# A change to a kernel

A Trainium2 kernel in raw Bass. Each change is traced through the code before it is run; then its result is given, and at the end why.

## The inputs

The reference program's inputs, by name, type and shape:

~~~text
L0_attn_x: float32 [4, 1024, 128]
L0_attn_w_q: float32 [128, 128]
L0_attn_w_k: float32 [128, 128]
L0_attn_w_v: float32 [128, 128]
L0_ffn_wg: float32 [128, 8]
L0_ffn_W: float32 [8, 128, 128]
L0_ffn_b: float32 [8, 128]
L1_attn_Wu: float32 [128, 128]
L1_attn_bu: float32 [128]
L1_attn_Wv: float32 [128, 128]
L1_attn_bv: float32 [128]
L1_attn_W1: float32 [64, 64]
L1_attn_b1: float32 [64]
L1_attn_W2: float32 [64, 64]
L1_attn_b2: float32 [64]
L1_attn_W3: float32 [64, 128]
L1_attn_b3: float32 [128]
L1_attn_Wo: float32 [128, 128]
L1_attn_bo: float32 [128]
L1_ffn_Wg: float32 [128, 8]
L1_ffn_W1: float32 [8, 128, 256]
L1_ffn_b1: float32 [8, 256]
L1_ffn_W2: float32 [8, 256, 128]
L1_ffn_b2: float32 [8, 128]
~~~

## The kernel

This version passes the check below. Parts that the changes do not touch are left out, as marked.

~~~python
from contextlib import ExitStack
import numpy as np
import concourse.bass as bass
from concourse import mybir
F32 = mybir.dt.float32
BF16 = mybir.dt.bfloat16
I32 = mybir.dt.int32
ALU = mybir.AluOpType
ACT = mybir.ActivationFunctionType
X = mybir.AxisListType.X
P = 128
D = 128
B, L = 4, 1024
T = B * L
NT = T // P
J = L // P
E = 8
CAP = T // E
H1 = 256
ROWW = D + 1
SLOTS0 = E * CAP
TILES0 = SLOTS0 // P
UNROLL = 8
HT = NT // 2
# ... lines 25 to 27 left out
FAR = 65536.0
FO = 64
KS = (0, 4, 2, 10, 1, 9, 5, 13)
NC = len(KS)
NFFT = 2 * L
RC = float(np.sqrt(0.5))
TC = float(np.cos(np.pi / 8))
TAU = float(np.tan(np.pi / 8))
HALF = 2
W = (B // HALF) * D
VGW = D + E
SCALE = float(D) ** -0.5
CONST = {}
# ... lines 41 to 48 left out
NCONST = _const_columns()
# ... lines 50 to 78 left out
def rope_tables():
    theta = np.float32(10000.0 ** (-2.0 * (np.arange(D // 2) - 1.0) / D))
    ang = np.arange(L, dtype=np.float32)[:, None] * theta.astype(np.float32)[None, :]
    ang = ang.astype(np.float64)
    co = np.repeat(np.cos(ang), 2, axis=1).T
    si = np.repeat(np.sin(ang), 2, axis=1).T * np.where(np.arange(D) % 2, -1.0, 1.0)[:, None]
    return np.ascontiguousarray(np.stack([co, si], 1).reshape(P, -1), np.float32)
def position_table():
    pos = np.arange(L, dtype=np.float32)[:, None]
    div = np.exp(np.arange(0, FO, 2, dtype=np.float32) * np.float32(-(np.log(np.float32(10000.0)) / np.float32(FO))),
                 dtype=np.float64).astype(np.float32)
    ang = (pos * div.astype(np.float32)).astype(np.float32).astype(np.float64)
    pe = np.zeros((L, FO), np.float32)
    pe[:, 0::2] = np.sin(ang)
    pe[:, 1::2] = np.cos(ang)
    return np.ascontiguousarray(pe.T)
def constants():
    c = np.zeros((P, NCONST), np.float32)
    p = np.arange(P)
    put = lambda name, v: c.__setitem__((slice(None), slice(*CONST[name])), np.broadcast_to(v, (P, CONST[name][1] - CONST[name][0])))
    put("ident", np.eye(P))
    put("before", (p[:, None] < p[None, :]))
    put("mask", np.where(p[None, :] > p[:, None], -1e38, 0.0))
    e = np.arange(E)
    put("rank", E - e)
    put("e_cap", e * CAP)
    put("carry", np.tile(np.arange(NT) > 0, E))
    put("carry_half", np.tile(np.arange(HT) > 0, E))
    t = np.arange(L, dtype=np.float32).reshape(J, P).T
    put("decay", 0.5 * np.exp(np.float32(-0.01) * t))
    put("minus_half", -0.5)
    put("tile_no", np.arange(TILES1H))
    token = np.arange(T).reshape(NT, P).T
    c = c.view(np.int32)
    for name, v in (("token", token), ("token2", 2 * token), ("token2b", 2 * token + 1)):
        c[:, slice(*CONST[name])] = v
    return c.view(np.float32)
R0_REL, R0_OH, R0_CUM = 2, 6, 11
R1_AT, R1_STEPS = 15, 30
R1_REL, R1_M2, R1_OH, R1_CUM = 2, 7, 12, 18
def routing_step(h, step):
    return R1_AT + R1_STEPS * h + step
RAD_F = 22
N_L1W = E + 4
FILT_AT = (0, 2)
FILT_RADIX_AT, FILT_DFT_AT = 6, 9
SPLIT_AT = 12
GATES_AT = (24, 25, 29)
NORM_AT = {23: [(0, 0), (0, 1)], 24: [(1, 0), (1, 1)], 27: [(2, 0)], 28: [(2, 1)]}
COUNTS_AT = 27
PARTS = (slice(0, 96), slice(32, 64), slice(64, 96), slice(64, 96))
MOE0_FROM = 8
GROUP = CAP // P
ADD_BEFORE_MAX = {22: (4, 8), 23: (12, 16), 25: (20, 24), 29: (24, 28), 31: (28, 30)}
ADD_BEHIND_ROW = {21: (0, 4), 22: (8, 12), 24: (16, 20)}
ROUTING_BEFORE_MAX = {26: 6, 28: 8}
ROUTING_BEHIND_ROW = {26: 6, 27: 10, 28: R1_STEPS}
W_RING = 6
RING_PAIRS = W_RING // 2
W_COLS = H1 + 2 + 3 * D
B1_AT, W2_AT, B2_AT = H1, H1 + 2, H1 + 2 + 2 * D
PAIRS1 = TILES1 // 2
RING = (16, 15)
LAYER_TURNS = 16 * TILES0 // RING[0]
def turn(l, n):
    return 16 * (n // RING[l] + 1) + l * LAYER_TURNS
def projections_at(n):
    at = {1: [(0, 1)]}
    for b in range(1, B):
        at[J * b - 4] = [(b, 0)]
        at[J * b - 2] = [(b, 1)]
    return at.get(n, [])
def gates_at(n):
    return n in GATES_AT
def expert0_at(n):
    return [n - MOE0_FROM] if 0 <= n - MOE0_FROM < E else []
BV_AT, BU_AT, BO_AT = 0, D, 2 * D
NBIAS = 3 * D
PRELUDE = -3
VU_ORDER = (0, 1, 2, 3, 8, 9, 10, 11, 4, 5, 12, 13, 6, 7, 14, 15)
FORWARD_AT, INVERSE_AT, BACK_AT = (None, 4), (0, 8), (14, 21)
RADIX_FIRST = 10
RADIX_AT = {0: 6, 1: 6, 2: 5, 3: 5, 4: 1, 5: 1, 6: 1, 7: 1}
RADIX_AT.update({r: 5 if r in (8, 9, 10, 14, 15, 16) else 4 for r in range(8, 21)})
SUM_AT, SUM_PIECES = 26, 4
SCATTER_IN_PRELUDE, SCATTER_PIECES = 12, 2
NORM_IN_SCATTER = (4, 12)
FIRST_INV_MATS = {3: (0, 1), 5: (2, 3), 14: (4, 5, 6, 7)}
INV_MATS_AFTER, FW_MATS_AFTER = 24, 16
BACK_A_AFTER = 58
ISSUES_APART = 2
ISSUES_APART_IN_ROUNDS = 2
def conv_at(r):
    if r == PRELUDE:
        vu = [("vu", k) for k in range(len(VU_ORDER))]
        return (vu[:5] + [("t", 2 * B - 2), ("t", 2 * B - 1)] + vu[5:8] + [("g", B - 1)] + vu[8:12] + [("rc", 2)] + vu[12:]
                + [("fw", c) for c in range(NC)])
    if FORWARD_AT[1] <= r < FORWARD_AT[1] + NC // 2:
        return [("fw", NC + 2 * (r - FORWARD_AT[1]) + u) for u in range(2)]
    for h in range(HALF):
        at = INVERSE_AT[h]
        if at <= r < at + NC // 2:
            return [("inv", NC * h + 2 * (r - at) + u) for u in range(2)]
        k = r - BACK_AT[h]
        if 0 <= k <= 4:
            return ([("yt", 4 * h + k)] if k < 4 else []) + ([("wo", 4 * h + k - 1)] if k else [])
    return []
def two_layer_kernel(nc, x_in, cst_in, rope_in, fw_in, iv_in, pe_in, wqk_in, wvg_in, w0_in, b0_in,
                     fsmall_in, wv_in, wu_in, wg1_in, bvuo_in, wo_in,
                      w12_in, out):
    ctx = ExitStack()
    with ctx:
        def sb(name, shape, dt=F32):
            return ctx.enter_context(nc.sbuf_tensor(name, shape, dt))
        def ps(name, shape):
            return ctx.enter_context(nc.psum_tensor(name, shape, F32))
        def sem(name):
            return ctx.enter_context(nc.semaphore(name))
        slots0 = nc.dram_tensor("slots0", (SLOTS0, ROWW), F32, kind="Internal").ap()
        slots1 = nc.dram_tensor("slots1", (SLOTS1, ROWW), F32, kind="Internal").ap()
        moe0 = nc.dram_tensor("moe0", (T, D), F32, kind="Internal").ap()
        moe1 = nc.dram_tensor("moe1", (2 * T, D), F32, kind="Internal").ap()
        xres = sb("xres", [P, NT, D])
        row = sb("row", [P, NT, ROWW])
        xT = sb("xT", [P, T])
        cst = sb("cst", [P, NCONST])
        identb = sb("identb", [P, P], BF16)
        beforeb = sb("beforeb", [P, P], BF16)
        maskb = sb("maskb", [P, P], BF16)
        onesb = sb("onesb", [P, P], BF16)
        w0 = sb("w0", [P, E, D])
        bias = sb("bias", [P, NBIAS])
        biasb = sb("biasb", [P, NBIAS], BF16)
        pickb = sb("pickb", [P, P], BF16)
# ... lines 213 to 255 left out
        WORK = 17408
        work = sb("work", [P, WORK])
        place = [0]
        def part(n, shape=None, **kw):
            a = work[:, place[0]:place[0] + n]
            place[0] += n
            assert place[0] <= WORK
            return a.rearrange(shape, **kw) if shape else a
# ... lines 264 to 303 left out
        S = [ps(f"psS{n}", [P, 2, 512]) for n in range(2)]
        TP = [ps(f"psT{n}", [P, 512]) for n in range(2)]
        O = [ps(f"psO{n}", [P, 512]) for n in range(2)]
        SB = [S[0][:, 0, :], S[0][:, 1, :], S[1][:, 0, :], S[1][:, 1, :]]
        def col(name, shape=None, **kw):
            a = cst[:, CONST[name][0]:CONST[name][1]]
            return a.rearrange(shape, **kw) if shape else a
        def table(k, half=None):
            a = tables[:, k, :, :].rearrange("p e i -> p (e i)")
            return (a if half is None else a[:, 0:E * HT]).rearrange("p (e i) -> p e i", e=E)
        def logits(half=None):
            a = lg[:, :, :].rearrange("p e i -> p (e i)")
            return (a if half is None else a[:, E * HT * half:E * HT * (half + 1)]).rearrange("p (e i) -> p e i", e=E)
        def one_hots(half=None):
            a = ohb[:, :, :].rearrange("p e i -> p (e i)")
            return a if half is None else a[:, 0:E * HT]
        REL, SCORE, EXPL, OH1, OH2, CUM = range(6)
        def ei(a):
            return a[:, :, :].rearrange("p e i -> p i e")
        def flat(a):
            return a[:, :, :].rearrange("p e i -> p (e i)")
        def over_e(a, n=NT):
            return a[:, 0:n].unsqueeze(1).to_broadcast([P, E, n])
        def over_i(name, n=NT):
            return col(name).unsqueeze(2).to_broadcast([P, E, n])
# ... lines 329 to 380 left out
        pt_full = sem("pt_full")
        pt_act = sem("pt_act")
        pt_dve = sem("pt_dve")
        o_full = sem("o_full")
        rrec_done = sem("rrec_done")
        o_done = sem("o_done")
        xs_loaded = [sem(f"xs_loaded{m}") for m in range(RING[0])]
        sent_back = [sem(f"sent_back{m}") for m in range(RING[0])]
        e_t = [sem(f"e_t{l}") for l in range(2)]
        e_xT = [sem(f"e_xT{l}") for l in range(2)]
        e_y = [sem(f"e_y{l}") for l in range(2)]
        e_ys = [sem(f"e_ys{l}") for l in range(2)]
        e_w = sem("e_w")
        e_h = sem("e_h")
        e_ha = sem("e_ha")
        y0_loaded = [sem(f"y0_loaded{g}") for g in range(B)]
        y0_used = sem("y0_used")
        uvg_full = sem("uvg_full")
        uv_taken = sem("uv_taken")
        g_full = sem("g_full")
        lg1_done = sem("lg1_done")
        slot1_ready = sem("slot1_ready")
        expert_ready = sem("expert_ready")
        sent1 = [sem(f"sent1_{n}") for n in range(3)]
        ids2_done = sem("ids2_done")
        rad = sem("rad")
        x_full = sem("x_full")
        pmul = sem("pmul")
        x_free = sem("x_free")
        y_ready = sem("y_ready")
        b_full = sem("b_full")
        b_free = sem("b_free")
        conv_done = sem("conv_done")
        yt_full = sem("yt_full")
        yt_free = sem("yt_free")
        wo_full = sem("wo_full")
        wo_done = sem("wo_done")
        back_a_loaded = [sem(f"back_a_loaded{b}") for b in range(2)]
        back_loaded = [sem(f"back_loaded{n}") for n in range(NT // 8)]
        gated2 = sem("gated2")
        sums_a = sem("sums_a")
        out_a = sem("out_a")
        out_ready = sem("out_ready")
        stored = sem("stored")
        issued = sem("issued")
        T_USES, O_USES = [], []
        for n in range(NT):
            T_USES += [("p", n, c) for c in range((n % J + 4) // 4)]
            if n == FILT_RADIX_AT - 1:
                T_USES += [("h", 0), ("h", 1)]
            if n in (FILT_DFT_AT, FILT_DFT_AT + 1):
                T_USES += [("f", 2 * (n - FILT_DFT_AT) + u) for u in range(2)]
            if n:
                O_USES.append(("o", n - 1))
            T_USES += [("x", e) for e in expert0_at(n)]
            O_USES += [("y", e) for e in expert0_at(n - 1)]
            if gates_at(n):
                g = GATES_AT.index(n)
                T_USES += [("t", 2 * g), ("t", 2 * g + 1)]
                O_USES.append(("g", g))
            if n == COUNTS_AT:
                O_USES.append(("c", 1))
        O_USES.append(("o", NT - 1))
        T_AT = {use: u for u, use in enumerate(T_USES)}
        O_AT = {use: u for u, use in enumerate(O_USES)}
        SECOND = [n for n in range(NT) if n % J >= 4]
        def t_bank(*use):
            return TP[T_AT[use] % 2]
        def o_bank(*use):
            return O[O_AT[use] % 2]
        def pt_full_at(n, c):
            return sum(use[0] == "p" for use in T_USES[:T_AT[("p", n, c)] + 1])
        def wait_emptied(eng, uses, u):
            if u < 2:
                return
            kind, n, *c = uses[u - 2]
            if kind == "p":
                eng.wait_ge(*((pt_dve, SECOND.index(n) + 1) if c[0] else (pt_act, n + 1)))
            elif kind == "c":
                eng.wait_ge(rt, routing_step(n - 1, R1_CUM))
            else:
                if kind == "t":
                    n += 2 * B
                if kind == "h":
                    n = 4 * n + 3
                eng.wait_ge({"h": filt_v_done, "x": e_xT[0], "f": fs_free, "t": tr_free, "g": lg1_done, "o": o_done, "y": e_ys[0]}[kind], n + 1)
        C_USES = [use for r in range(PRELUDE, PAIRS1) for use in conv_at(r)]
        C_AT = {use: u for u, use in enumerate(C_USES)}
        def c_bank(*use):
            return SB[C_AT[use] % 4]
        def wait_c_emptied(eng, *use):
            if C_AT[use] < 4:
                return
            kind, n = C_USES[C_AT[use] - 4]
            if kind == "rc":
                eng.wait_ge(rt, routing_step(n - 1, R1_CUM))
            else:
                done = {"vu": uv_taken, "t": tr_free, "g": lg1_done, "fw": x_free, "inv": b_free, "yt": yt_free, "wo": wo_done}
                eng.wait_ge(done[kind], n + 1 + (2 * B if kind == "t" else 0))
        S_USES = [("pr", 0), ("pr", 1), ("s", 0)]
        for n in range(NT):
            for b, h in projections_at(n):
                S_USES += [("pr", 4 * b + 2 * h + u) for u in range(2)]
            if n + 1 < NT:
                S_USES.append(("s", n + 1))
            if n in FILT_AT:
                S_USES.append(("f", FILT_AT.index(n)))
        LAST_S, seen = {}, {}
        for use in S_USES:
# ... lines 490 to 492 left out
        def wait_sent_back(eng, l, n):
            eng.wait_ge(sent_back[n % RING[l]], turn(l, n))
        def radix_forward(eng, steps, count, v, a, pm_, ej_, uv_):
            tt, stt = eng.tensor_tensor, eng.scalar_tensor_tensor
            def did(ins):
                ins.then_inc(steps, 1)
                count[0] += 1
                return count[0]
            def after(step):
                eng.wait_ge(steps, step)
# ... lines 503 to 570 left out
            def fill_slots(l, dst, n):
                for i in range(0, n, 8):
                    sp.dma_start(dst[i * P:(i + 8) * P, :].rearrange("(i p) w -> p i w", p=P),
                                 xs[:, :, :]).then_inc(slots_filled[l], 16)
# ... lines 575 to 583 left out
            def load_rows(l, src, n):
                m = n % RING[l]
                if n >= RING[l]:
                    wait_sent_back(sp, l, n - RING[l])
                sp.dma_start(row_slots[l][m], src[n * P:(n + 1) * P, :]).then_inc(xs_loaded[m], 16)
# ... lines 589 to 606 left out
            def wait_sent1(h):
                for s, n in zip(sent1, (HT // 2, HT // 2, HT)):
                    sp.wait_ge(s, 16 * n * (h + 1))
            def load_mats(c, src):
                sp.dma_start(mats[:, c, :, :], src[:, c * 4 * P:(c + 1) * 4 * P]).then_inc(mats_loaded[c], 16)
            def inverse_mats(h, c):
                sp.wait_ge(x_full, NC * h + c + 1)
                load_mats(c, iv_in)
# ... lines 615 to 648 left out
        def _(pool):
# ... lines 650 to 655 left out
            pool.tensor_copy(ids, col("token").bitcast(I32)).then_inc(ids_done, 1)
            def inverse_std(k, a=0, n=J):
                g = slice(J * (k % B) + a, J * (k % B) + a + n)
                pool.wait_ge(aggr_done, J * k + a + n)
                pool.tensor_scalar(veps[:, g], mv[:, g, 1], 1e-5, None, ALU.add).then_inc(veps_done, n)
                pool.wait_ge(veps_done, J * k + a + n)
                pool.tensor_tensor(rstd[:, g], veps[:, g], col("minus_half")[:, 0:n], ALU.pow).then_inc(rstd_done, n)
            n_issued = [0]
            def after_issue(apart=ISSUES_APART):
                n_issued[0] += 1
                if n_issued[0] % apart == 0:
                    pool.wait_ge(issued, n_issued[0])
            def dispatch(h, k, i):
                i += HT * h
                pool.indirect_dma_start(slots1[:, :], bass.IndirectOffsetOnAxis(ap=(slot1, slot2)[k][:, i:i + 1], axis=0),
                                        row[:, i, :], None, bounds_check=SLOTS1 - 1, oob_is_err=False,
                                        engine_sem=issued).then_inc(sent1[2 if k else i % HT // 8], 16)
                after_issue(ISSUES_APART_IN_ROUNDS if h else ISSUES_APART)
            def second_ids(h, g):
                at = slice(HT * h + 8 * g, HT * h + 8 * g + 8)
                pool.wait_ge(sent1[g], 16 * HT // 2 * (h + 1))
                pool.tensor_copy(ids[:, at], col("token2b").bitcast(I32)[:, at]).then_inc(ids_done, 1)
            def scatter_rows(dst, slots, bound, done):
                for i in range(NT):
                    pool.indirect_dma_start(dst[:, :], bass.IndirectOffsetOnAxis(ap=slots[:, i:i + 1], axis=0),
                                            row[:, i, :], None, bounds_check=bound, oob_is_err=False,
                                            engine_sem=issued).then_inc(done, 16)
                    after_issue()
            def send_back(l, n, dst, bound):
                m = n % RING[l]
                pool.wait_ge(e_ys[l], n // 2 + 1 if l else n // GROUP + 1)
                pool.wait_ge(xs_loaded[m], turn(l, n))
                pool.indirect_dma_start(
                    dst[:, :], bass.IndirectOffsetOnAxis(ap=row_slots[l][m][:, D:ROWW].bitcast(I32), axis=0),
                    ys[:, n % UNROLL, :], None, bounds_check=bound, oob_is_err=False,
                    engine_sem=issued).then_inc(sent_back[m], 16)
                after_issue(ISSUES_APART_IN_ROUNDS if l else ISSUES_APART)
            for g in range(B):
                inverse_std(g)
            pool.wait_ge(xn_done, NT)
            pool.wait_ge(ids_done, 1)
            pool.wait_ge(slots_filled[0], 16 * TILES0 // 8)
            pool.wait_ge(slot0_ready, 1)
            scatter_rows(slots0, slot0, SLOTS0 - 1, sent0)
            pool.wait_ge(moe0_filled, 16 * NT // 8)
            for k in range(TILES0):
                send_back(0, k, moe0, T - 1)
            pool.wait_ge(sent0, 16 * NT)
            pool.tensor_copy(ids, col("token2").bitcast(I32)).then_inc(ids_done, 1)
            for g in range(B - 1):
                tiles = slice(J * g, J * g + J)
                inverse_std(B + g)
                pool.wait_ge(rstd_done, J * (B + g + 1))
                pool.tensor_tensor(nbias[:, tiles], mv[:, tiles, 0], rstd[:, tiles], ALU.mult).then_inc(neg_done, 1)
                pool.wait_ge(neg_done, g + 1)
                pool.tensor_scalar(nbias[:, tiles], nbias[:, tiles], -1.0, None, ALU.mult).then_inc(nbias_done, 1)
            pool.wait_ge(ids_done, 2)
            pool.wait_ge(xn_done, NT + NT // 2)
            pool.wait_ge(slots_filled[1], 16 * TILES1 // 8)
            pool.wait_ge(slot1_ready, 2)
            for i in range(HT):
                if i in NORM_IN_SCATTER:
                    inverse_std(2 * B - 1, J // 2 * NORM_IN_SCATTER.index(i), J // 2)
                dispatch(0, 0, i)
            for g in range(2):
                second_ids(0, g)
            pool.wait_ge(ids_done, 4)
            for i in range(HT):
                dispatch(0, 1, i)
            second_half = [(0, i) for i in range(HT)] + [(1, i) for i in range(HT)]
            def dispatch_second(j):
                k, i = second_half[j]
                if k and i == 0:
                    for g in range(2):
                        second_ids(1, g)
                    pool.wait_ge(ids_done, 6)
                dispatch(1, k, i)
            pool.wait_ge(xn_done, 2 * NT)
            pool.wait_ge(slot1_ready, 4)
            for j in range(SCATTER_IN_PRELUDE):
                dispatch_second(j)
            for p in range(PAIRS1):
                for n in (2 * p, 2 * p + 1):
                    send_back(1, n, moe1, 2 * T - 1)
                for j in range(SCATTER_PIECES):
                    at = SCATTER_IN_PRELUDE + SCATTER_PIECES * p + j
                    if at < 2 * HT:
                        dispatch_second(at)
        @block.scalar
        def _(act):
            act.dma_start(fw_small[0:FO + 1, :], fsmall_in).then_inc(filt_loaded, 16)
            act.dma_start(pe_sb[0:FO, :], pe_in).then_inc(filt_loaded, 16)
            act.wait_ge(cst_loaded, 16)
            for o, name in ((identb, "ident"), (beforeb, "before"), (maskb, "mask")):
                act.activation(o[:, :], col(name), ACT.Copy).then_inc(casts_done, 1)
            def take_transposes(k0):
                for u in range(2):
                    act.wait_ge(tr_full, k0 + u + 1)
                    act.activation(xT[:, 512 * ((k0 + u) % 8):512 * ((k0 + u) % 8) + 512], TP[u][:, :],
                                   ACT.Copy).then_inc(tr_free, 1)
            def take_values(g):
                take_transposes(2 * g)
                for u in range(4):
                    n = 4 * g + u
                    i = 2 * n
                    act.wait_ge(vg_full, n + 1)
                    pv = O[n % 2][:, 0:2 * VGW].rearrange("p (i w) -> p i w", w=VGW)
                    act.activation(vsb[:, i:i + 2, :], pv[:, :, 0:D], ACT.Copy)
                    act.activation(lg[:, :, i:i + 2].rearrange("p e i -> p i e"), pv[:, :, D:VGW],
                                   ACT.Copy).then_inc(vg_free, 1)
            def filter_layer(k):
                act.wait_ge(f_full, k + 1)
                act.activation(hx[0:FO, :], S[0][0:FO, :, :].rearrange("p a m -> p (a m)"), ACT.Identity,
                               bias=(f1b, f2b)[k], scale=(1.0, 0.5)[k]).then_inc(f_act, 1)
                act.wait_ge(f_act, 3 * k + 1)
                act.activation(ht[0:FO, :], hx[0:FO, :], ACT.Square, scale=float(np.sqrt(0.044715))).then_inc(f_act, 1)
            def filter_tanh(k):
                act.wait_ge(f_dve, 2 * k + 1)
                act.activation(hg[0:FO, :], ht[0:FO, :], ACT.Tanh, scale=float(np.sqrt(2 / np.pi))).then_inc(f_act, 1)
# ... lines 775 to 778 left out
            def filter_values():
                act.wait_ge(f_full, 3)
                for j in range(J):
                    act.activation(filt_v[:, j, :], t_bank("h", j // 4)[:, (j % 4) * D:(j % 4) * D + D], ACT.Copy,
                                   scale=col("decay")[:, j:j + 1]).then_inc(filt_v_done, 1)
            def filter_spectrum(u):
                act.wait_ge(fs_full, u + 1)
                act.activation(hspec[:, 2 * u:2 * u + 2, :, :].rearrange("p c a d -> p (c a d)"),
                               t_bank("f", u)[:, :], ACT.Copy).then_inc(fs_free, 1)
            def filter_class0():
                act.wait_ge(fs_free, 4)
                for a in range(2):
                    act.activation(hspec0[:, a, :, :], hspec[:, 0, a, :].unsqueeze(1).to_broadcast([P, 2, D]),
                                   ACT.Copy).then_inc(hspec_done, 1)
                act.wait_ge(hspec_done, 2)
                act.activation(hspec0[0:1, 1, :, :], hspec0[0:1, 1, :, :], ACT.Copy, scale=0.0).then_inc(hspec_done, 1)
                act.activation(hspec0[0:1, 0, 1, :], hspec[0:1, 0, 1, :], ACT.Copy).then_inc(hspec_done, 1)
            def split_bias(k):
                act.wait_ge(bias_loaded, 16)
                if k:
                    act.wait_ge(split_sub, k)
                act.activation(biasb[PARTS[k], :], bias[PARTS[k], :], ACT.Copy).then_inc(split_done, 1)
            def exp_rows(n):
                i = n % J
                act.wait_ge(bias_done, n + 1)
                if n >= 2:
                    act.wait_ge(pt_full, pt_full_at(n - 2, (i - 2) % J // 4))
                act.activation(prob[n % 2][:, 0:(i + 1) * P],
                               S[n % 2][:, :, :].rearrange("p a m -> p (a m)")[:, 0:(i + 1) * P], ACT.Exp,
                               bias=negmax[:, n:n + 1], scale=SCALE,
                               accum_out=rsum[:, n:n + 1]).then_inc(exp_done, 1)
            def take_pt(n):
                act.wait_ge(pt_full, pt_full_at(n, 0))
                if n >= 2:
                    act.wait_ge(o_full, n - 1)
                k = min(4, n % J + 1)
                act.activation(pT[n % 2][:, 0:k, :].rearrange("p j q -> p (j q)"), t_bank("p", n, 0)[:, 0:k * P],
                               ACT.Copy).then_inc(pt_act, 1)
            def norm_rows(g, part):
                act.wait_ge(nbias_done, g + 1)
                for i in range(J * g + 4 * part, J * g + 4 * part + 4):
                    act.activation(row[:, i, 0:D], xres[:, i, :], ACT.Identity, bias=nbias[:, i:i + 1],
                                   scale=rstd[:, i:i + 1]).then_inc(xn_done, 1)
            def take_transposed(u, bank):
                act.wait_ge(tr_full, 2 * B + u + 1)
                act.activation(xT[:, 512 * u:512 * u + 512], bank[:, :], ACT.Copy).then_inc(tr_free, 1)
            def take_gates(g, bank):
                act.wait_ge(g_full, g + 1)
                act.activation(ei(logits(g // 2))[:, J * (g % 2):J * (g % 2) + J, :],
                               bank[:, 0:J * E].rearrange("p (i e) -> p i e", e=E), ACT.Copy).then_inc(lg1_done, 1)
            def routing_exp(h):
                act.wait_ge(rt, routing_step(h, R1_REL))
                act.activation(flat(table(EXPL, h)), flat(table(REL, h)), ACT.Exp).then_inc(rt_exp, 1)
            def second_exp(h):
                act.wait_ge(rt, routing_step(h, R1_M2))
                act.activation(em2[:, 0:HT], m2[:, 0:HT], ACT.Exp).then_inc(rt_exp, 1)
            def copy_weights(p):
                act.wait_ge(expert_ready, 1 + 2 * p // TILES1H)
                if p >= RING_PAIRS:
                    act.wait_ge(e_ys[1], p - RING_PAIRS + 1)
                for t in range(2):
                    n = 2 * p + t
                    e = act.value_load(expert[0:1, n:n + 1], min_val=0, max_val=E - 1)
                    act.activation(pair_w[p % RING_PAIRS][:, t, :],
                                   w12[:, bass.ds(e, 1), :].rearrange("p e h -> p (e h)"), ACT.Copy).then_inc(e_w, 1)
            exp_rows(0)
            for n in range(NT):
                take_pt(n)
                if n + 1 < NT:
                    exp_rows(n + 1)
                if n in FILT_AT:
                    act.wait_ge(filt_loaded, 32)
                    filter_layer(FILT_AT.index(n))
                if n - 1 in FILT_AT:
                    filter_tanh(FILT_AT.index(n - 1))
                if n == FILT_RADIX_AT - 1:
                    filter_values()
                if n in (FILT_DFT_AT, FILT_DFT_AT + 1):
                    for u in range(2):
                        filter_spectrum(2 * (n - FILT_DFT_AT) + u)
                if n == FILT_DFT_AT + 2:
                    filter_class0()
                if 0 <= n - SPLIT_AT < 2 * len(PARTS) and (n - SPLIT_AT) % 2 == 0:
                    split_bias((n - SPLIT_AT) // 2)
                for g, part in NORM_AT.get(n, []):
                    norm_rows(g, part)
                if gates_at(n):
                    g = GATES_AT.index(n)
                    for u in (2 * g, 2 * g + 1):
                        take_transposed(u, t_bank("t", u))
                    take_gates(g, o_bank("g", g))
                if n == COUNTS_AT - 1:
                    routing_exp(0)
                if n == COUNTS_AT:
                    second_exp(0)
                for e in expert0_at(n):
                    act.wait_ge(e_t[0], e + 1)
                    if e >= 2:
                        act.wait_ge(e_y[0], e - 1)
                    act.activation(xsT0[e % 2], t_bank("x", e)[:, :], ACT.Copy).then_inc(e_xT[0], 1)
            def take_projection(u):
                act.wait_ge(uvg_full, u + 1)
                if u == 8:
                    act.wait_ge(y0_used, NT)
                unit = VU_ORDER[u]
                q = unit % 8
                b, j = divmod(4 * q, J)
                o = vv[b // 2][:, j:j + 4, (b % 2) * D:(b % 2 + 1) * D] if unit < 8 else uu[:, 4 * q:4 * q + 4, :]
                act.activation(o, c_bank("vu", u).rearrange("p (t d) -> p t d", d=D), ACT.Copy).then_inc(uv_taken, 1)
            def take_inverse(v):
                act.wait_ge(b_full, v + 1)
                act.activation(spec[v // NC][:, v % NC, :, :].rearrange("p a w -> p (a w)"),
                               c_bank("inv", v), ACT.Copy).then_inc(b_free, 1)
            def take_y(q):
                act.wait_ge(yt_full, q + 1)
                act.activation(yT[:, 512 * q:512 * q + 512], c_bank("yt", q), ACT.Copy).then_inc(yt_free, 1)
            def take_rows(p):
                act.wait_ge(e_t[1], p + 1)
                if p >= 2:
                    act.wait_ge(e_h, p - 1)
                act.activation(xsT[:, p % 2, :], TP[0][:, 0:2 * P], ACT.Copy).then_inc(e_xT[1], 1)
            def hidden(p):
                act.wait_ge(e_h, p + 1)
                if p:
                    act.wait_ge(e_y[1], p)
                for k in range(4):
                    last = act.activation(hT[:, k, :], TP[1][:, k * P:(k + 1) * P], ACT.Relu,
                                          bias=pair_w[p % RING_PAIRS][:, k // 2, B1_AT + k % 2:B1_AT + k % 2 + 1])
                last.then_inc(e_ha, 1)
            act.wait_ge(y0_used, (B - 1) * J)
            for r in range(PRELUDE, PAIRS1):
                if 0 <= r + 2 < PAIRS1:
                    copy_weights(r + 2)
                for kind, k in conv_at(r):
                    if kind == "vu":
                        take_projection(k)
                    if kind == "t":
                        take_transposed(k, c_bank("t", k))
                    if kind == "g":
                        take_gates(k, c_bank("g", k))
# ... lines 919 to 937 left out
        def _(pe):
            def mm(o, lhsT, rhs, start=True, stop=True):
                return pe.matmul(o, lhsT, rhs, start=start, stop=stop)
# ... lines 941 to 960 left out
            def routing_counts(k, bank):
                half = k - 1 if k else None
                pe.wait_ge(rt, routing_step(half, R1_OH) if k else R0_OH)
                n = E * (HT if k else NT)
                mm(bank[:, 0:n], beforeb[:, :], one_hots(half))
                mm(bank[:, n:2 * n], onesb[:, :], one_hots(half)).then_inc(rt_mm, 1)
            def filter_layer(k):
                if k:
                    pe.wait_ge(f_dve, 2 * k)
                if k < 2:
                    wait_scores_bank(("f", k))
                    for h in range(2):
                        r = (pe_sb[0:FO, :], hg[0:FO, :])[k][:, 512 * h:512 * h + 512]
                        last = mm(S[0][0:FO, h, :], (f1w, f2w)[k], r)
                else:
                    pe.wait_ge(twos_done, 1)
                    for j in range(J):
                        if j % 4 == 0:
                            wait_emptied(pe, T_USES, T_AT[("h", j // 4)])
                        last = mm(t_bank("h", j // 4)[:, (j % 4) * P:(j % 4) * P + P], hg[0:FO + 1, j * P:(j + 1) * P], f3w)
                last.then_inc(f_full, 1)
            def dft(o, a, c, s):
                for n in range(2):
                    mm(o[n], mats[:, c, 2 * n, :], a[:, 0, :], stop=False)
                    last = mm(o[n], mats[:, c, 2 * n + 1, :], a[:, 1, :], start=False)
                last.then_inc(s, 1) if s else None
            def filter_spectrum(u):
                pe.wait_ge(fw_loaded, 16)
                pe.wait_ge(rad_f, RAD_F)
                wait_emptied(pe, T_USES, T_AT[("f", u)])
                for c in (2 * u, 2 * u + 1):
                    o = t_bank("f", u)[:, 256 * (c % 2):256 * (c % 2) + 256].rearrange("p (a w) -> p a w", a=2)
                    dft([o[:, 0, :], o[:, 1, :]], filt_spec[:, c, :, :], c, fs_full if c % 2 else None)
            def project(b, h):
# ... lines 995 to 1002 left out
            def scores(n):
                b, i = n // J, n % J
                wait_scores_bank(("s", n))
                pe.wait_ge(rope_done, 4 * b + (2 if i < 4 else 4))
                q = qk[b % 2][:, 0, i * P:(i + 1) * P]
                for c in range((i + 4) // 4):
                    w = min(512, (i + 1) * P - 512 * c)
                    diagonal = c == i // 4
                    last = mm(S[n % 2][:, c, 0:w], q, qk[b % 2][:, 1, 512 * c:512 * c + w], stop=not diagonal)
                    if diagonal:
                        last = mm(S[n % 2][:, c, w - P:w], identb[:, :], maskb[:, :], start=False)
                last.then_inc(s_full, 1)
            def wait_scores_bank(use):
                before = LAST_S[use]
                if before is not None:
                    kind, n = before
                    pe.wait_ge(*{"pr": (rope_mul, 2 * n + 2), "s": (exp_done, n + 1), "f": (f_act, 3 * n + 1)}[kind])
            def transpose_probs(n):
                i = n % J
                pe.wait_ge(exp_done, n + 1)
                for c in range((i + 4) // 4):
                    wait_emptied(pe, T_USES, T_AT[("p", n, c)])
                    for j in range(4 * c, min(4 * c + 4, i + 1)):
                        last = pe.transpose(t_bank("p", n, c)[:, (j - 4 * c) * P:(j - 4 * c + 1) * P],
                                            prob[n % 2][:, j * P:(j + 1) * P], ident)
                    last.then_inc(pt_full, 1)
            def weigh_values(n):
# ... lines 1030 to 1032 left out
                for j in range(i + 1):
                    if j == 4:
                        pe.wait_ge(pt_dve, SECOND.index(n) + 1)
                    last = mm(o_bank("o", n)[:, 0:D], pT[n % 2][:, j, :], vsb[:, b * J + j, :], start=j == 0, stop=j == i)
                last.then_inc(o_full, 1)
            def transpose_norms(u, bank):
                for q in range(4):
                    pe.wait_ge(xn_done, NT + 4 * u + q + 1)
                    last = pe.transpose(bank[:, q * P:(q + 1) * P], row[:, 4 * u + q, 0:D], ident)
                last.then_inc(tr_full, 1)
            def gates(g, bank):
                pe.wait_ge(l1_w_loaded, 16 * N_L1W)
                for i in range(J * g, J * g + J):
                    pe.wait_ge(tr_free, 2 * B + i // 4 + 1)
                    last = mm(bank[:, (i % J) * E:(i % J) * E + E], xT[:, i * P:(i + 1) * P], wg1[:, :])
                last.then_inc(g_full, 1)
            def expert0_rows(e):
                wait_emptied(pe, T_USES, T_AT[("x", e)])
                for t in range(GROUP):
                    k = GROUP * e + t
                    pe.wait_ge(xs_loaded[k % RING[0]], turn(0, k))
                    last = pe.transpose(t_bank("x", e)[:, t * P:(t + 1) * P], row_slots[0][k % RING[0]][:, 0:D], ident)
                last.then_inc(e_t[0], 1)
            def expert0_out(e):
                pe.wait_ge(moe0_w_loaded, 32)
                pe.wait_ge(e_xT[0], e + 1)
                wait_emptied(pe, O_USES, O_AT[("y", e)])
                for t in range(GROUP):
                    last = mm(o_bank("y", e)[:, t * D:(t + 1) * D], xsT0[e % 2][:, t * P:(t + 1) * P], w0[:, e, :])
                last.then_inc(e_y[0], 1)
            pe.wait_ge(cst_loaded, 16)
            pe.wait_ge(w_a_loaded, 16)
            for g in range(B):
                transpose_tokens(g)
                values_and_gates(g)
                if g == 1:
                    pe.wait_ge(rope_loaded, 32)
                    project(0, 0)
            pe.wait_ge(casts_done, 3)
            pe.wait_ge(ones_done, 2)
            scores(0)
            pe.wait_ge(vg_free, 16)
            routing_counts(0, O[0])
            pe.wait_ge(filt_loaded, 32)
            for n in range(NT):
                for b, h in projections_at(n):
                    project(b, h)
                if n + 1 < NT:
                    scores(n + 1)
                if n in FILT_AT:
                    filter_layer(FILT_AT.index(n))
                transpose_probs(n)
                if n == FILT_RADIX_AT - 1:
                    filter_layer(2)
                if n in (FILT_DFT_AT, FILT_DFT_AT + 1):
                    for u in range(2):
                        filter_spectrum(2 * (n - FILT_DFT_AT) + u)
                if n == 1:
                    pe.wait_ge(rt, R0_CUM)
                if n:
                    weigh_values(n - 1)
                for e in expert0_at(n):
                    expert0_rows(e)
                for e in expert0_at(n - 1):
                    expert0_out(e)
                if gates_at(n):
                    g = GATES_AT.index(n)
                    for u in (2 * g, 2 * g + 1):
                        wait_emptied(pe, T_USES, T_AT[("t", u)])
                        transpose_norms(u, t_bank("t", u))
                    wait_emptied(pe, O_USES, O_AT[("g", g)])
                    gates(g, o_bank("g", g))
                if n == COUNTS_AT:
                    wait_emptied(pe, O_USES, O_AT[("c", 1)])
                    routing_counts(1, o_bank("c", 1))
            weigh_values(NT - 1)
            def project_vu(u):
                wait_c_emptied(pe, "vu", u)
                unit = VU_ORDER[u]
                o = c_bank("vu", u)
                for t in range(4):
                    i = 4 * (unit % 8) + t
                    mm(o[:, t * D:(t + 1) * D], pickb[0:96, :], biasb[0:96, (BV_AT, BU_AT)[unit // 8]:(BV_AT, BU_AT)[unit // 8] + D],
                       stop=False)
                    last = mm(o[:, t * D:(t + 1) * D], xT[:, i * P:(i + 1) * P], (wv, wu)[unit // 8][:, :], start=False)
                last.then_inc(uvg_full, 1)
            pe.wait_ge(exp_done, NT)
            pe.wait_ge(split_done, len(PARTS))
            pe.wait_ge(pick_done, 4)
            def forward(u):
                if u % NC == 0:
                    pe.wait_ge(rad, RAD_F * (u // NC + 1))
                pe.wait_ge(*((mats_loaded[u % NC], 32) if u >= NC else (fw_loaded, 16)))
                wait_c_emptied(pe, "fw", u)
                o = c_bank("fw", u)
                dft([o[:, 0:W], o[:, W:2 * W]], spec[u // NC][:, u % NC, :, :], u % NC, x_full)
            def inverse(v):
                hf, c = divmod(v, NC)
                pe.wait_ge(y_ready, v + 1)
                pe.wait_ge(mats_loaded[c], (16, 48)[hf])
                wait_c_emptied(pe, "inv", v)
                o = c_bank("inv", v)
                dft([o[:, 0:W], o[:, W:2 * W]], spec[hf][:, c, :, :], c, b_full)
            def transpose_y(q):
                if q % 4 == 0:
                    pe.wait_ge(conv_done, 2 * (q // 4) + 2)
                wait_c_emptied(pe, "yt", q)
                for t in range(4):
                    b, j = divmod(4 * q + t, J)
                    last = pe.transpose(c_bank("yt", q)[:, t * P:(t + 1) * P],
                                        vv[b // 2][:, j, (b % 2) * D:(b % 2 + 1) * D], ident)
                last.then_inc(yt_full, 1)
            def project_y(q):
                pe.wait_ge(yt_free, q + 1)
                wait_c_emptied(pe, "wo", q)
                for t in range(4):
                    i = 4 * q + t
# ... lines 1150 to 1211 left out
        def _(dve):
# ... lines 1213 to 1222 left out
            def norm_rows(k, a=0, n=J):
                g = k % B
                dve.wait_ge(rstd_done, J * k + a + n)
                for i in range(J * g + a, J * g + a + n):
                    ts(row[:, i, 0:D], xres[:, i, :], mv[:, i, 0:1], rstd[:, i:i + 1], ALU.subtract,
                       ALU.mult).then_inc(xn_done, 1)
            def filter_cubic(k):
                dve.wait_ge(f_act, 3 * k + 2)
                stt(ht[0:FO, :], ht[0:FO, :], 1.0, hx[0:FO, :], ALU.add, ALU.mult).then_inc(f_dve, 1)
            def filter_gelu(k):
                dve.wait_ge(f_act, 3 * k + 3)
                stt(hg[0:FO, :], hg[0:FO, :], 1.0, hx[0:FO, :], ALU.add, ALU.mult).then_inc(f_dve, 1)
            n_rt = [0]
            def rstep(ins):
                ins.then_inc(rt, 1)
                n_rt[0] += 1
                yield
                dve.wait_ge(rt, n_rt[0])
            def best_expert(half, n):
                src, rel, score = logits(half), table(REL, half), table(SCORE, half)
                yield from rstep(dve.tensor_reduce(m1[:, 0:n], ei(src), X, ALU.max))
                yield from rstep(tt(rel[:, :, :], src[:, :, :], over_e(m1, n), ALU.subtract))
                yield from rstep(stt(score[:, :, :], rel[:, :, :], 0.0, over_i("rank", n), ALU.is_ge, ALU.mult))
                yield from rstep(dve.tensor_reduce(best[:, 0:n], ei(score), X, ALU.max))
                yield from rstep(tt(table(OH1, half)[:, :, :], score[:, :, :], over_e(best, n), ALU.is_equal))
            def inverse_sum(half, n, gate):
                yield from rstep(dve.tensor_reduce(best[:, 0:n], ei(table(EXPL, half)), X, ALU.add))
                yield from rstep(dve.reciprocal(gate, best[:, 0:n]))
            def earlier_tokens(k, half, n, bank):
                cum, score = flat(table(CUM, half)), flat(table(SCORE, half))
                dve.wait_ge(rt_mm, k + 1)
                before, total = bank[:, 0:E * n], bank[:, E * n:2 * E * n]
                yield from rstep(dve.tensor_tensor_scan(cum, col("carry_half" if k else "carry"), total, 0.0, ALU.mult, ALU.add))
                yield from rstep(tt(score, cum, total, ALU.subtract))
                yield from rstep(tt(score, score, before, ALU.add))
# ... lines 1258 to 1307 left out
            def take(steps, count):
                for _ in range(count):
                    next(steps, None)
            def finish(steps):
                for _ in steps:
                    pass
            n_rad = [0]
            def did(ins):
                ins.then_inc(rad, 1)
                n_rad[0] += 1
                return n_rad[0]
            def after(step):
                dve.wait_ge(rad, step)
# ... lines 1321 to 1404 left out
                def add(n):
                    u = n % 4
                    dve.wait_ge(rope_mul, 2 * (n + 1))
                    o = qk[b % 2][:, u % 2, 512 * (u // 2):512 * (u // 2) + 512]
                    tt(o, o, rtmp[:, n % 2, :], ALU.add).then_inc(rope_done, 1)
# ... lines 1410 to 1421 left out
            def row_max(n):
                dve.wait_ge(s_full, n + 1)
                dve.tensor_reduce(negmax[:, n:n + 1],
                                  S[n % 2][:, :, :].rearrange("p a m -> p (a m)")[:, 0:(n % J + 1) * P], X, ALU.max,
                                  negate=True).then_inc(max_done, 1)
                dve.wait_ge(max_done, n + 1)
                ts(negmax[:, n:n + 1], negmax[:, n:n + 1], SCALE, None, ALU.mult).then_inc(bias_done, 1)
            def take_pt(n):
                if n not in SECOND:
                    return
                dve.wait_ge(pt_full, pt_full_at(n, 1))
                dve.wait_ge(o_full, n - 1)
                k = n % J + 1 - 4
                dve.tensor_copy(pT[n % 2][:, 4:4 + k, :].rearrange("p j q -> p (j q)"),
                                t_bank("p", n, 1)[:, 0:k * P]).then_inc(pt_dve, 1)
            def attention_row(n):
                dve.wait_ge(o_full, n + 1)
                dve.wait_ge(rrec_done, n + 1)
                stt(xres[:, n, :], o_bank("o", n)[:, 0:D], rrec[:, n:n + 1], xres[:, n, :], ALU.mult,
                    ALU.add).then_inc(o_done, 1)
            def expert0_bias(e):
                if e >= 2:
                    for k in range(GROUP * (e - 2), GROUP * (e - 1)):
                        wait_sent_back(dve, 0, k)
                dve.wait_ge(e_y[0], e + 1)
                tt(ys[:, GROUP * (e % 2):GROUP * (e % 2 + 1), :], o_bank("y", e)[:, :].rearrange("p (t d) -> p t d", d=D),
                   y0[:, e, :].unsqueeze(1).to_broadcast([P, GROUP, D]), ALU.add).then_inc(e_ys[0], 1)
            def add_experts(i):
                g, j = divmod(i, J)
                dve.wait_ge(y0_loaded[g], 16)
                dve.wait_ge(o_done, i + 1)
                stt(xres[:, i, :], y0_groups[g][:, j, :], gate0[:, i:i + 1], xres[:, i, :], ALU.mult, ALU.add).then_inc(y0_used, 1)
            def tile_stats(i):
                dve.wait_ge(y0_used, i + 1)
                dve.bn_stats(stats[:, i, :], xres[:, i, :]).then_inc(stats_done, 1)
            def tile_aggr(i):
                dve.wait_ge(stats_done, NT + i + 1)
                dve.bn_aggr(mv[:, i, :], stats[:, i, :]).then_inc(aggr_done, 1)
            def add_tiles(first, end):
                for stage in (add_experts, tile_stats, tile_aggr):
                    for i in range(first, end):
                        stage(i)
# ... lines 1464 to 1473 left out
            for n in range(NT):
                for b, h in projections_at(n):
                    rotate(b, h)
                if n - 1 in FILT_AT:
                    filter_cubic(FILT_AT.index(n - 1))
                if n - 2 in FILT_AT:
                    filter_gelu(FILT_AT.index(n - 2))
                if n == FILT_RADIX_AT:
                    dve.wait_ge(filt_v_done, J)
                if n in ADD_BEFORE_MAX:
                    add_tiles(*ADD_BEFORE_MAX[n])
                take(first_routing, ROUTING_BEFORE_MAX.get(n, 0))
                if n + 1 < NT:
                    row_max(n + 1)
# ... lines 1488 to 1499 left out
                for e in expert0_at(n - 1):
                    dve.wait_ge(moe0_w_loaded, 32)
                    expert0_bias(e)
                if n in ADD_BEHIND_ROW:
                    add_tiles(*ADD_BEHIND_ROW[n])
                take(first_routing, ROUTING_BEHIND_ROW.get(n, 0))
                if n == NT - 1:
                    norm_rows(2 * B - 1, 0, J // 2)
# ... lines 1508 to 1548 left out
            def radix_passes():
                dve.wait_ge(uv_taken, 4)
                yield from radix_forward(dve, rad, n_rad, vv[0], spec[0], pm, ej, uv)
                dve.wait_ge(uv_taken, 16)
                yield from radix_forward(dve, rad, n_rad, vv[1], spec[1], pm, ej, uv)
                for hf in range(HALF):
                    yield from radix_back(hf)
            def add_y(q):
                dve.wait_ge(wo_full, q + 1)
                r_ = xres[:, 4 * q:4 * q + 4, :]
                tt(r_, c_bank("wo", q).rearrange("p (t d) -> p t d", d=D), r_, ALU.add).then_inc(wo_done, 1)
# ... lines 1560 to 1601 left out
def kernel(**inputs):
# ... lines 1603 to 1636 left out
    for name, v in args.items():
        v = np.ascontiguousarray(v)
        arrays[f"in_{name}"] = v
        aps.append(nc.dram_tensor(f"in_{name}", v.shape, mybir.dt.from_np(v.dtype), kind="ExternalInput").ap())
    aps.append(nc.dram_tensor("out", (B, L, D), F32, kind="ExternalOutput").ap())
# ... lines 1642 to 1644 left out
~~~

## The check

Each version is built for the chip and then run in the instruction-level simulator with its race detector on. The run must end, and the outputs must be finite and agree with the reference within bounds. A version can fail by a data race, a semaphore race, a deadlock, NaN or inf, wrong values, a read of memory that it has not written, or a refusal by the build. The simulator fills memory that was never written with NaN and refuses most reads of bytes that still belong to an earlier tile.

## Change 1, to the kernel above

~~~diff
--- before.py
+++ after.py
@@ -123,16 +123,17 @@
 FILT_AT = (0, 2)
 FILT_RADIX_AT, FILT_DFT_AT = 6, 9
 SPLIT_AT = 12
-GATES_AT = (24, 25, 29)
-NORM_AT = {23: [(0, 0), (0, 1)], 24: [(1, 0), (1, 1)], 27: [(2, 0)], 28: [(2, 1)]}
-COUNTS_AT = 27
+TOKENS_AT = (23, 24, 29)
+GATES_AT = (23, 24, 29)
+NORM_AT = {22: [(0, 0), (0, 1)], 23: [(1, 0), (1, 1)], 28: [(2, 0), (2, 1)]}
+COUNTS_AT = 25
 PARTS = (slice(0, 96), slice(32, 64), slice(64, 96), slice(64, 96))
 MOE0_FROM = 8
 GROUP = CAP // P
-ADD_BEFORE_MAX = {22: (4, 8), 23: (12, 16), 25: (20, 24), 29: (24, 28), 31: (28, 30)}
-ADD_BEHIND_ROW = {21: (0, 4), 22: (8, 12), 24: (16, 20)}
-ROUTING_BEFORE_MAX = {26: 6, 28: 8}
-ROUTING_BEHIND_ROW = {26: 6, 27: 10, 28: R1_STEPS}
+ADD_BEFORE_MAX = {22: (8, 16), 27: (20, 24), 29: (24, 28), 31: (28, 30)}
+ADD_BEHIND_ROW = {21: (0, 8), 26: (16, 20)}
+ROUTING_BEFORE_MAX = {26: R1_STEPS}
+ROUTING_BEHIND_ROW = {24: 12, 25: 10}
 W_RING = 6
 RING_PAIRS = W_RING // 2
 W_COLS = H1 + 2 + 3 * D
@@ -161,8 +162,8 @@
 RADIX_AT = {0: 6, 1: 6, 2: 5, 3: 5, 4: 1, 5: 1, 6: 1, 7: 1}
 RADIX_AT.update({r: 5 if r in (8, 9, 10, 14, 15, 16) else 4 for r in range(8, 21)})
 SUM_AT, SUM_PIECES = 26, 4
-SCATTER_IN_PRELUDE, SCATTER_PIECES = 12, 2
-NORM_IN_SCATTER = (4, 12)
+SCATTER_IN_PRELUDE, SCATTER_PIECES = 20, 2
+NORM_IN_SCATTER = (6, 14, 24)
 FIRST_INV_MATS = {3: (0, 1), 5: (2, 3), 14: (4, 5, 6, 7)}
 INV_MATS_AFTER, FW_MATS_AFTER = 24, 16
 BACK_A_AFTER = 58
@@ -425,6 +426,8 @@
         issued = sem("issued")
         T_USES, O_USES = [], []
         for n in range(NT):
+            if n in TOKENS_AT:
+                T_USES += [("t", 2 * TOKENS_AT.index(n) + u) for u in range(2)]
             T_USES += [("p", n, c) for c in range((n % J + 4) // 4)]
             if n == FILT_RADIX_AT - 1:
                 T_USES += [("h", 0), ("h", 1)]
@@ -436,7 +439,6 @@
             O_USES += [("y", e) for e in expert0_at(n - 1)]
             if gates_at(n):
                 g = GATES_AT.index(n)
-                T_USES += [("t", 2 * g), ("t", 2 * g + 1)]
                 O_USES.append(("g", g))
             if n == COUNTS_AT:
                 O_USES.append(("c", 1))
@@ -702,25 +704,32 @@
                 send_back(0, k, moe0, T - 1)
             pool.wait_ge(sent0, 16 * NT)
             pool.tensor_copy(ids, col("token2").bitcast(I32)).then_inc(ids_done, 1)
-            for g in range(B - 1):
+            def second_norm(g):
                 tiles = slice(J * g, J * g + J)
                 inverse_std(B + g)
                 pool.wait_ge(rstd_done, J * (B + g + 1))
                 pool.tensor_tensor(nbias[:, tiles], mv[:, tiles, 0], rstd[:, tiles], ALU.mult).then_inc(neg_done, 1)
                 pool.wait_ge(neg_done, g + 1)
                 pool.tensor_scalar(nbias[:, tiles], nbias[:, tiles], -1.0, None, ALU.mult).then_inc(nbias_done, 1)
+            second_norm(0)
+            second_norm(1)
             pool.wait_ge(ids_done, 2)
             pool.wait_ge(xn_done, NT + NT // 2)
             pool.wait_ge(slots_filled[1], 16 * TILES1 // 8)
             pool.wait_ge(slot1_ready, 2)
+            def norms_in_scatter(j):
+                if j == NORM_IN_SCATTER[0]:
+                    second_norm(2)
+                if j in NORM_IN_SCATTER[1:]:
+                    inverse_std(2 * B - 1, J // 2 * (NORM_IN_SCATTER.index(j) - 1), J // 2)
             for i in range(HT):
-                if i in NORM_IN_SCATTER:
-                    inverse_std(2 * B - 1, J // 2 * NORM_IN_SCATTER.index(i), J // 2)
+                norms_in_scatter(i)
                 dispatch(0, 0, i)
             for g in range(2):
                 second_ids(0, g)
             pool.wait_ge(ids_done, 4)
             for i in range(HT):
+                norms_in_scatter(HT + i)
                 dispatch(0, 1, i)
             second_half = [(0, i) for i in range(HT)] + [(1, i) for i in range(HT)]
             def dispatch_second(j):
@@ -843,6 +852,10 @@
                                    w12[:, bass.ds(e, 1), :].rearrange("p e h -> p (e h)"), ACT.Copy).then_inc(e_w, 1)
             exp_rows(0)
             for n in range(NT):
+                if n in TOKENS_AT:
+                    g = TOKENS_AT.index(n)
+                    for u in (2 * g, 2 * g + 1):
+                        take_transposed(u, t_bank("t", u))
                 take_pt(n)
                 if n + 1 < NT:
                     exp_rows(n + 1)
@@ -864,8 +877,6 @@
                     norm_rows(g, part)
                 if gates_at(n):
                     g = GATES_AT.index(n)
-                    for u in (2 * g, 2 * g + 1):
-                        take_transposed(u, t_bank("t", u))
                     take_gates(g, o_bank("g", g))
                 if n == COUNTS_AT - 1:
                     routing_exp(0)
@@ -1081,6 +1092,11 @@
                     scores(n + 1)
                 if n in FILT_AT:
                     filter_layer(FILT_AT.index(n))
+                if n in TOKENS_AT:
+                    g = TOKENS_AT.index(n)
+                    for u in (2 * g, 2 * g + 1):
+                        wait_emptied(pe, T_USES, T_AT[("t", u)])
+                        transpose_norms(u, t_bank("t", u))
                 transpose_probs(n)
                 if n == FILT_RADIX_AT - 1:
                     filter_layer(2)
@@ -1097,9 +1113,6 @@
                     expert0_out(e)
                 if gates_at(n):
                     g = GATES_AT.index(n)
-                    for u in (2 * g, 2 * g + 1):
-                        wait_emptied(pe, T_USES, T_AT[("t", u)])
-                        transpose_norms(u, t_bank("t", u))
                     wait_emptied(pe, O_USES, O_AT[("g", g)])
                     gates(g, o_bank("g", g))
                 if n == COUNTS_AT:
~~~

### Trace

1. The hunks, in order.
- Constants: `TOKENS_AT = (23, 24, 29)`, `GATES_AT`, `NORM_AT`, `COUNTS_AT = 25`, and the DVE add and routing schedules. They touch `row`, `xT`, TP and O banks, `xn_done`, `nbias_done`, `rt`.
- `SCATTER_IN_PRELUDE` 12 to 20, `NORM_IN_SCATTER` to three places. They touch `slots1`, `sent1`, `rstd`.
- `T_USES`: "t" uses move ahead of the "p" uses of their round.
- Pool: `second_norm` is a function. Group 2 moves into the scatter at j = 6, group 3's halves to j = 14 and 24.
- ACT: `take_transposed` moves before `take_pt(n)`.
- PE: `transpose_norms` moves before `transpose_probs(n)`.

2. Do the T banks keep their hand-over? Rounds 22 to 25 give p(22,0), p(22,1), t0, t1, p(23,0), p(23,1), t2, t3, p(24,0), p(25,0). t0 waits `pt_act` 23, given by `take_pt(22)`; t1 waits `pt_dve` for row 22. p(23,0) waits `tr_free` 9, which ACT gives at the top of n = 23. p(25,0) waits t3's `tr_free` 12. Round 29: t4 follows p(28,0) and t5 follows p(28,1). List, PE and ACT agree in order, so each bank has one predecessor, and it is waited for.

3. Can PE and ACT stall at the moved transposes? At n = 23 PE issues `scores(24)`, needing `rope_mul` 32 from DVE n = 22, then waits `xn_done` 33 to 40. ACT issues `norm_rows(0, 0)` and `(0, 1)` at the end of n = 22, on `nbias_done` 1. Pool's `second_norm(0)` needs tiles 0 to 7 aggregated, which DVE does behind row 21. ACT n = 22 does not need the round-23 transposes. For group 1, DVE adds (8, 16) before `row_max(23)`, Pool gives `nbias_done` 2, ACT normalises at the end of n = 23, and PE reads at n = 24. No cycle. The SP loads behind `y0_loaded` are left out, so their own preconditions cannot be seen.

4. O banks: o22, g0, o23, g1, o24, c1, o25, o26. g1 waits `lg1_done` 1. c1 waits g1, `lg1_done` 2, from ACT n = 24. o26 at PE n = 27 waits `rt` 15 + 18 = 33. DVE has taken 12 + 10 = 22 steps by the end of n = 25, so 37 is reached. `routing_counts(1)` waits `rt` 27, reached behind row 24. `routing_exp(0)` falls at ACT n = 24 and `second_exp(0)` at 25, the same offsets from the counts as before. The body of `routing1` is left out; the printed counts fit.

5. Does group 2's norm hang in the scatter? Pool passes `slot1_ready` 2 after DVE's routing at n = 26 (the incrementing lines are left out), dispatches six tiles, then needs tiles 16 to 23. These are added behind row 26 and before `row_max(28)` at n = 27. ACT waits `nbias_done` 3 at n = 28; nothing DVE does at n = 27 needs that. At j = 14 Pool needs tiles 24 to 27, added at n = 29. PE passes its n = 29 transposes with group 2 from ACT n = 28. At j = 24 the index gives J // 2 * 1 = 4, tiles 28 to 31. Their aggregation ends after DVE's `norm_rows(7, 0, 4)`, which needs only j = 14. That closes.

6. Can group 3's `xn_done` increments from DVE stand in for ACT's group 2? DVE's first group-3 norm is at n = 31, after `row_max(31)`, which needs `s_full` 32. PE issues `scores(31)` at n = 30, after its waits for `xn_done` 56 at n = 29. The order holds.

7. `SCATTER_IN_PRELUDE = 20`. `second_half` has 16 items of k = 0, then 16 of k = 1. The prelude formerly stopped at j = 11, all k = 0. Now j = 16 to 19 are `dispatch(1, 1, 0..3)`, in the prelude. Which semaphore do they increment? `sent1[2 if k else i % HT // 8]` gives `sent1[2]`. The 16 DMAs of `dispatch(0, 1, i)` increment the same semaphore, and `wait_sent1(0)` waits for it at 16 * 16 * 1 = 256.

8. How was it ordered before? Item 16 was reached at 12 + 2p, so p = 2. By then Pool had run `send_back(1, 0..5)`, each with `pool.wait_ge(xs_loaded[m], turn(l, n))`. `xs_loaded` comes from SP's `load_rows` of layer 1, which must follow SP's `wait_sent1(0)`, the first half's wait. The call's line is left out, but the helper exists for h = 0 and 1, and a load of `slots1` needs it. Hence 256 had been seen by SP before any second-half increment of `sent1[2]`.

9. What orders it now? Pool's waits between `dispatch(0, 1, 15)` and `dispatch(1, 1, 0)` are:
- `xn_done` 2 * NT and `slot1_ready` 4, which concern normalisation and routing;
- `issued`, in `after_issue`, the issue count passed as `engine_sem`, separate from the completion increment on `sent1`;
- `second_ids(1, 0)` and `(1, 1)`: `pool.wait_ge(sent1[g], 16 * HT // 2 * (h + 1))` with g = 0 and 1, 256 each;
- `ids_done` 6, from the copies behind those waits.

None names `sent1[2]`, and none follows SP's wait.

10. Could the completions of `sent1[0]` and `sent1[1]` imply the older ones of `sent1[2]`? The second-half k = 0 DMAs were issued after the first-half k = 1 ones. The Trainium skill's DMA page says completion is not tied to issue: two DMAs through one engine are not ordered in their writes, and nothing orders DMAs across the 16 engines. It does say a semaphore increment is a strongly ordered write behind earlier writes of its own SDMA engine, and SWDGE posts +1 from all 16. That is a property of the silicon's engine streams, not a wait in this program, and Pool's acquisition of the other two semaphores is not one of `sent1[2]`. Even under it, SP's wait for 256 stays unordered with the increments above 256.

11. Consequence with numbers. After the prelude up to 20 DMAs, 320 counts, may be outstanding or landed on `sent1[2]`. 256 can be formed by 15 first-half scatters plus one second-half scatter. The same DMA page warns of this for two DMAs in flight on one semaphore. A row of `slots1` from the missing scatter could then be loaded stale, a secondary data race.

12. Remaining places. For `sent1[0]`, Pool waits for 128 before any second-half increment, so SP's wait for 128 there has one meaning. `second_ids(1, g)` rewrites `ids` for tiles 16 to 31 only after their k = 0 scatters completed at 256. Rounds: 20 + 2p + j < 32 ends at p = 5, covering all 32 items once. No new operand is illegal; Pool still touches only SBUF.

13. Weighing. The moved transposes, gates and norms close by their waits. The larger prelude removes the only chain (SP's `wait_sent1(0)`, `xs_loaded`, `send_back`) that separated the two generations of `sent1[2]`. This lack of order exists on every schedule, and the possible stale load follows from it. The forecast is a semaphore race on `sent1[2]`; the residual doubt lies in the left-out SP lines and in how strictly the detector treats SWDGE increments.

Verdict before the run: it fails with a semaphore race (chance of passing: 14 in 100).

### Result

The version passed the check.

## Why change 1 passed

A near version deadlocked:

~~~text
DeadlockException: Deadlock detected!
simulate(): machine quiescent with 21 timeline(s) still parked — deadlock:
  Core 0: ACT waits for PE, PE waits for ACT.
  Core 0: ACT is stuck at I-1722 (EventSemaphore, just before kernel.py:821): pt_full (Sem162) is 34 and must be >= 35. PE I-4457 (Matmult, kernel.py:1034) would add 1, but comes 3 instructions after I-4454, where PE is stuck; 13 more instructions would add to it.
  Core 0: PE is stuck at I-4454 (Matmult, kernel.py:1034): tr_free (Sem135) is 8 and must be >= 9. ACT I-1728 (Activation, kernel.py:830) would add 1, but comes 4 instructi
~~~

From that version to this one:

~~~diff
--- before.py
+++ after.py
@@ -718,9 +718,11 @@
             pool.wait_ge(slots_filled[1], 16 * TILES1 // 8)
             pool.wait_ge(slot1_ready, 2)
+            def norms_in_scatter(j):
+                if j == NORM_IN_SCATTER[0]:
+                    second_norm(2)
+                if j in NORM_IN_SCATTER[1:]:
+                    inverse_std(2 * B - 1, J // 2 * (NORM_IN_SCATTER.index(j) - 1), J // 2)
             for i in range(HT):
-                if i == NORM_IN_SCATTER[0]:
-                    second_norm(2)
-                if i in NORM_IN_SCATTER[1:]:
-                    inverse_std(2 * B - 1, J // 2 * (NORM_IN_SCATTER.index(i) - 1), J // 2)
+                norms_in_scatter(i)
                 dispatch(0, 0, i)
             for g in range(2):
@@ -728,4 +730,5 @@
             pool.wait_ge(ids_done, 4)
             for i in range(HT):
+                norms_in_scatter(HT + i)
                 dispatch(0, 1, i)
             second_half = [(0, i) for i in range(HT)] + [(1, i) for i in range(HT)]
@@ -850,4 +853,8 @@
             exp_rows(0)
             for n in range(NT):
+                if n in TOKENS_AT:
+                    g = TOKENS_AT.index(n)
+                    for u in (2 * g, 2 * g + 1):
+                        take_transposed(u, t_bank("t", u))
                 take_pt(n)
                 if n + 1 < NT:
@@ -867,8 +874,4 @@
                 if 0 <= n - SPLIT_AT < 2 * len(PARTS) and (n - SPLIT_AT) % 2 == 0:
                     split_bias((n - SPLIT_AT) // 2)
-                if n in TOKENS_AT:
-                    g = TOKENS_AT.index(n)
-                    for u in (2 * g, 2 * g + 1):
-                        take_transposed(u, t_bank("t", u))
                 for g, part in NORM_AT.get(n, []):
                     norm_rows(g, part)
~~~

The order of two hand-overs in round 23 could most easily have broken. `T_USES` puts `("t", 0)` and `("t", 1)` before `("p", 23, 0)`, so PE fills both T banks with transposed tokens. Its first matmul of `transpose_probs(23)` then waits for `tr_free` 9.

The code's rule is that ACT must empty the shared T banks in the order in which PE fills them. Here `take_transposed(u, t_bank("t", u))` stands before `take_pt(n)`. ACT gives `tr_free` 9, PE transposes row 23, and `take_pt(23)` gets its `pt_full`.

The near version took the tokens later in the round, after `take_pt(n)`. `take_pt(23)` waits for `pt_full_at(23, 0)`: 12 + 12 uses in two batches, 10 for rows 16 to 22, and one more make 35. The message shows exactly this: ACT stuck with `pt_full` at 34 of 35, PE with `tr_free` at 8 of 9, each behind the other.

The other lines that differ move the norms of the scatter, which Pool reaches only behind `slot1_ready` 2, so they have no part in the stop in round 23. They do matter later: with `NORM_IN_SCATTER` as it stands, the near version's single loop to `HT` never reaches j = 24, and the last four tiles would get no `rstd`.

The longer prelude is likely kept in order too, by Pool's waits in `second_ids(1, g)` and for `ids_done` 6. No run isolates that point.

The trace in hindsight. The forecast was wrong. Steps 10, 11 and 13 went wrong. Step 9's list is right: no Pool wait there names `sent1[2]`. The error is to conclude from it that nothing separates the two generations of `sent1[2]`. Step 10 states the facts that answer this and then dismisses them as "not a wait in this program". Step 13 repeats the error when it calls the chain through SP the only one. Step 12 is sound.

`pool.wait_ge(sent1[g], 16 * HT // 2 * (h + 1))` with h = 1 waits for scatters issued after every `dispatch(0, 1, i)`. By the DMA skill page, SWDGE posts +1 from all 16 engines, and each such write lands only after every earlier write of its engine. With both semaphores at 256, the older increments of `sent1[2]` have likely landed too, before `dispatch(1, 1, 0)` is issued. Step 11's mix of 15 old scatters and one new one then cannot arise. Which ordering the checker credits is not shown; its pass alone settles nothing about the chip.

Step 2 did close the deadlock, with the right wait.

To carry over. When a transpose is moved ahead of others on shared PSUM banks, check that the emptying engine's takes move with it. When a later SWDGE scatter reuses a semaphore, check whether a full-count wait on scatters issued in between already covers the older increments.
